# A change to a kernel

A Trainium2 kernel in raw Bass. Each change is traced through the code before it is run; then its result is given, and at the end why.

## The inputs

From the reference program:

~~~python
kernel_name = 'mk_gnn_resnorm_d2_gnn_r8_7d9b43'
_drawn_inputs = setup_inputs
def setup_inputs(seed: int=0):
    np.random.seed(seed)
    _w = jnp.asarray
    def _rec_inputs():
        import jax
        import jax.numpy as jnp
        _gk = jax.random.key(seed)
        x = 0.0001712 + 1 * jax.random.normal(jax.random.fold_in(_gk, 1), (12500, 16), jnp.float32)
        src = jax.random.randint(jax.random.fold_in(_gk, 2), (400000,), 0, 12500, jnp.int32)
        dst = jax.random.randint(jax.random.fold_in(_gk, 3), (400000,), 0, 12500, jnp.int32)
        _o = jnp.argsort(dst, stable=True)
        src = src[_o]
        dst = dst[_o]
        return (x, src, dst)
    x, src, dst = _rec_inputs()
    def _L0_gnn_setup():
        import jax, jax.numpy as jnp
        import numpy as np
        STALK_DIM = 16
        N_NODES = 6250
        N_EDGES = 50000
        HIDDEN = 64
        key = jax.random.key(seed)
        k1, k2, k3, k4 = jax.random.split(key, 4)
        d = STALK_DIM
        x = jax.random.normal(k1, (N_NODES, d), dtype=jnp.float32)
        edge_index = jax.random.randint(k2, (2, N_EDGES), 0, N_NODES, dtype=jnp.int64)
        W1 = jax.random.normal(k3, (HIDDEN, 2 * d), dtype=jnp.float32) * (1.0 / np.sqrt(2 * d))
        b1 = jnp.zeros((HIDDEN,), dtype=jnp.float32)
        W2 = jax.random.normal(k4, (d, HIDDEN), dtype=jnp.float32) * (1.0 / np.sqrt(HIDDEN))
        b2 = jnp.zeros((d,), dtype=jnp.float32)
        return {'x': x, 'edge_index': edge_index, 'W1': W1, 'b1': b1, 'W2': W2, 'b2': b2}
    _L0_gnn_all = _L0_gnn_setup()
    _L0_gnn_in = {k: v for k, v in _L0_gnn_all.items() if k in ('W1', 'b1', 'W2', 'b2')}
    del _L0_gnn_all
    def _L1_gnn_setup():
        import jax, jax.numpy as jnp
        import numpy as np
        key = jax.random.key(seed)
        k1, k2, k3, k4 = jax.random.split(key, 4)
        N, E, D = (12500, 400000, 16)
        x = jax.random.normal(k1, (N, D), dtype=jnp.float32)
        edge_index = jax.random.randint(k2, (2, E), 0, N, dtype=jnp.int64)
        s = 1.0 / np.sqrt(D)
        W1 = jax.random.normal(k3, (D, 16), dtype=jnp.float32) * s
        b1 = jnp.zeros((16,), dtype=jnp.float32)
        W2 = jax.random.normal(k4, (16, 16), dtype=jnp.float32) * s
        b2 = jnp.zeros((16,), dtype=jnp.float32)
        return {'x': x, 'edge_index': edge_index, 'W1': W1, 'b1': b1, 'W2': W2, 'b2': b2}
    _L1_gnn_all = _L1_gnn_setup()
    _L1_gnn_in = {k: v for k, v in _L1_gnn_all.items() if k in ('W1', 'b1', 'W2', 'b2')}
    del _L1_gnn_all
    return {'x': x, 'src': src, 'dst': dst, 'L0_gnn_W1': _L0_gnn_in['W1'], 'L0_gnn_b1': _L0_gnn_in['b1'], 'L0_gnn_W2': _L0_gnn_in['W2'], 'L0_gnn_b2': _L0_gnn_in['b2'], 'L1_gnn_W1': _L1_gnn_in['W1'], 'L1_gnn_b1': _L1_gnn_in['b1'], 'L1_gnn_W2': _L1_gnn_in['W2'], 'L1_gnn_b2': _L1_gnn_in['b2']}
def setup_inputs(seed=0):
    import zlib
    import numpy as np
    out = dict(_drawn_inputs(seed))
    spreads = {'L0_gnn_b1': (0.0, 0.8),
     'L0_gnn_b2': (0.0, 0.53),
     'L1_gnn_b1': (0.0, 0.1),
     'L1_gnn_b2': (0.0, 0.1)}
    factors = {}
    for name, (base, spread) in spreads.items():
        noise = np.random.default_rng([zlib.crc32(name.encode()), seed]).standard_normal(out[name].shape)
        drawn = base * np.exp(spread * noise) if base else spread * noise
        out[name] = jnp.asarray(drawn.astype(out[name].dtype))
    for name, factor in factors.items():
        out[name] = (out[name] * factor).astype(out[name].dtype)
    return out
~~~

## The kernel

This version passes the check below. Parts that the changes do not touch are left out, as marked.

~~~python
import math
import numpy as np
import concourse.bass as bass
import concourse.mybir as mybir
from contextlib import ExitStack
def ceil_div(a, b):
    return -(-a // b)
def gnn_kernel(nc, x, src, dst, mlp_w1, mlp_b1, mlp_w2, mlp_b2, gcn_w1, gcn_b1, gcn_w2, gcn_b2, out):
    F32, I32, BF16, U8 = mybir.dt.float32, mybir.dt.int32, mybir.dt.bfloat16, mybir.dt.uint8
    ALU, ACT, AX = mybir.AluOpType, mybir.ActivationFunctionType, mybir.AxisListType
    P = 128
    N, D = x.shape
# ... lines 13 to 16 left out
    NW = NB // 2
# ... lines 18 to 22 left out
    BANK = 512
# ... lines 24 to 26 left out
    CH = 8
    CPR = WID // CH
# ... lines 29 to 31 left out
    NST = 488
    assert NST * P >= (E + (CH - 1) * ROWS) // CH + ROWS * (NW - 1) + (P - 1) * NW
    LW = 512
    NONE = LW * P
    ZERO = NST * P
    FAR = 1 << 20
    BAD = (1 << 22) - 1
    G = NST // 2
# ... lines 40 to 44 left out
    HALF = NB // 2
# ... lines 46 to 53 left out
    XW = 3 * D
    RW = 3 * D + 2
    ctx = ExitStack()
    with ctx:
        ctx.enter_context(nc.allow_non_contiguous_dma(reason="small transposed weights"))
        def sb(name, shape, dt=F32, of=None):
            return (of or ctx).enter_context(nc.sbuf_tensor(name, shape, dt))
        def sem(name):
            return ctx.enter_context(nc.semaphore(name))
        def dram(name, shape, dt=F32):
            return nc.dram_tensor(name, shape, dt, kind="Internal").ap()
        dst_samples = dram("dst_samples", [P, BLOCKS])
        dst_blocks = dram("dst_blocks", [P * BLOCKS, BLOCK])
        key_rows = dram("key_rows", [EP, P])
        chunk_keys = dram("chunk_keys", [P * CPR, CH])
        dst_wide = dram("dst_wide", [P, WID], BF16)
        xd_rows = dram("xd_rows", [P * CPR, CH * XW])
        src_list = dram("src_list", [NONE, 1])
# ... lines 72 to 79 stand in the diff
        before = sb("before", [P, P])
        first = sb("first", [P, P])
# ... lines 82 to 86 left out
        b1c = sb("b1c", [P, 1])
# ... lines 88 to 98 left out
        src_idx = sb("src_idx", [P, LW], I32)
        dst_idx = sb("dst_idx", [P, LW], I32)
# ... lines 101 to 141 left out
        pb = ExitStack()
# ... lines 143 to 170 left out
        tots = sb("tots", [P, 2, NW], of=pb)
        sts_i = sb("sts_i", [P, 2, NW], I32, of=pb)
        sts = sb("sts", [P, 2, NW + 1], of=pb)
        sts_end = sb("sts_end", [P, 2, NW + 1], of=pb)
        lead = sb("lead", [P, 2, NW + 1], of=pb)
        cums = sb("cums", [P, NW], of=pb)
        shift = sb("shift", [P, 1], of=pb)
        at_src = sb("at_src", [P, NW], of=pb)
# ... lines 179 to 185 stand in the diff
        pad_c = sb("pad_c", [P, 1], of=pb)
        put_pad = sb("put_pad", [P, 1], I32, of=pb)
        val_pad = sb("val_pad", [P, 1], of=pb)
        lists = sb("lists", [P, 2, LW], of=pb)
        list_keep = sb("list_keep", [P, 2, LW], of=pb)
# ... lines 191 to 222 left out
        xs_buf = [sb(f"xs_buf{k}", [P, 2, CH, XW], of=pe_) for k in range(4)]
# ... lines 224 to 229 left out
        hid = sb("hid", [P, 4, BANK], of=pe_)
        refl = [sb(f"refl{k}", [P, 2 * CH, 2, D], of=pe_) for k in range(4)]
# ... lines 232 to 234 left out
        whole = [sb(f"whole{k}", [P, 2 * CH, 2, D], of=pe_) for k in range(2)]
# ... lines 236 to 240 left out
        msg_out = [sb(f"msg_out{k}", [P, 2, 2 * CH, RW], BF16, of=pe_) for k in range(2)]
        rel_st = [sb(f"rel_st{k}", [P, 2 * CH, 2], BF16, of=pe_) for k in range(2)]
        pe_.close()
        pf = ExitStack()
        ctx.enter_context(pf)
        got = [sb(f"got{k}", [P, 2, CH * RW], BF16, of=pf) for k in range(4)]
        lane_hot2 = [sb(f"lane_hotb{k}", [P, 2 * CH, 2 * P], BF16, of=pf) for k in range(2)]
        rel_neg2 = sb("rel_negb", [P, FAR_TILES2], of=pf)
        apart2 = sb("apartb", [P, FAR_TILES2, 2 * P], BF16, of=pf)
# ... lines 250 to 256 stand in the diff
        agg = sb("agg", [P, NB, D], of=pf)
        tmp = sb("tmp", [P, NB, D], of=pf)
        node_xt = sb("node_xt", [P, NG * P], of=pf)
        pf.close()
        ps = ctx.enter_context(nc.psum_tensor("ps", [P, 8 * BANK], F32))
# ... lines 262 to 282 left out
        ps_val = [ps[:, k * BANK:k * BANK + CH * 3 * D].rearrange("p (t c) -> p t c", c=3 * D) for k in range(4)]
# ... lines 284 to 301 left out
        list_zeroed, lists_cleared, none_cleared = sem("list_zeroed"), sem("lists_cleared"), sem("none_cleared")
# ... lines 303 to 319 left out
        xd_got = [sem(f"xd_got{k}") for k in range(4)]
# ... lines 321 to 324 left out
        ph_ready, hid_ready = sem("ph_ready"), sem("hid_ready")
        pv_ready, refl_ready = sem("pv_ready"), sem("refl_ready")
        lhot_ready, msgs_ready, group_done = sem("lhot_ready"), sem("msgs_ready"), sem("group_done")
        msgs_cleared, rest_ready, rel_copied, pieces_copied = sem("msgs_cleared"), sem("rest_ready"), sem("rel_copied"), sem("pieces_copied")
        pacc_ready, acc_added = sem("pacc_ready"), sem("acc_added")
        msg_stored = [sem(f"msg_stored{k}") for k in range(2)]
        got_rows = [sem(f"got_rows{k}") for k in range(4)]
        lhot2_ready = [sem(f"lhot2_ready{l}") for l in range(3)]
        pacc2_ready = [sem(f"pacc2_ready{l}") for l in range(3)]
# ... lines 334 to 338 left out
        val_copied = [sem(f"val_copied{l}") for l in range(2)]
        val_stored = [[sem(f"val_stored{l}_{k}") for k in range(2)] for l in range(2)]
        parts_ready = [sem(f"parts_ready{l}") for l in range(3)]
        nt_in, nt_ready, nt_copied, nh_ready = sem("nt_in"), sem("nt_ready"), sem("nt_copied"), sem("nh_ready")
        key_copied = sem("key_copied")
        xs_used = sem("xs_used")
        neg_ready, apart_ready, far_ready = sem("neg_ready"), sem("apart_ready"), sem("far_ready")
# ... lines 346 to 352 left out
        def later(i, q, n):
            return not isinstance(i, int) or i * 4 + q >= n
# ... lines 355 to 357 left out
        flat = "a b -> (a b)"
        key_v = key_rows.rearrange(flat).rearrange("(p t) -> p t", p=P)
# ... lines 360 to 367 stand in the diff
        N_WEIGHTS = 3 * 4 + 2 + 2 + 2 + 2 + 2 * PER
        MARKS = 2 * NW + 1
        LAST = G // 4 - 1
        p3_done = sem("p3_done")
# ... lines 372 to 374 left out
        def _(sp):
# ... lines 376 to 384 left out
            sp.dma_start(key_v, key_f[:, :]).then_inc(keys_stored, 16)
# ... lines 386 to 394 stand in the diff
            sp.dma_start(dst_wide, dst_perm[:, :, :].rearrange("p j e -> p (j e)")).then_inc(sorted_stored, 16)
            sp.wait_ge(marks_put, 16 * MARKS)
            for l, of in enumerate((src_list, dst_list)):
# ... lines 398 to 400 left out
            def load_wide(row, e):
                sp.dma_start(dw_in[e][:, :], dst_wide_v[bass.ds(row * WID, WID)].partition_broadcast(P)).then_inc(dw_got[e], 16)
# ... lines 403 to 418 left out
            sp.dma_start(turn8_v, turned_8[:, :, :]).then_inc(wide_stored, 16)
# ... lines 420 to 459 stand in the diff
            sp.wait_ge(out_stored, 32)
        @block.gpsimd
        def _(pool):
# ... lines 463 to 486 left out
            def gather(into, table, index):
                return pool.indirect_dma_start(out=into, out_offset=None, in_=table,
                                               in_offset=bass.IndirectOffsetOnAxis(index, 0))
            pool.wait_ge(blocks_stored, 32)
            for s in range(PROBES):
                pool.wait_ge(probe_ready, s + 1)
                for h in range(HALF):
                    at = s % 2 * HALF + h
                    gather(found[:, h, :], dst_samples if s < 2 else dst_blocks, probe_i[:, at:at + 1]).then_inc(found_got, 16)
# ... lines 496 to 499 left out
            for c in range(COLS):
                gather(keys[0][:, c * P:(c + 1) * P], key_rows, seg_idx[:, c:c + 1]).then_inc(seg_got, 16)
            def mark(into, at, value):
                pool.indirect_dma_start(out=into, out_offset=bass.IndirectOffsetOnAxis(at, 0), in_=value, in_offset=None,
                                        bounds_check=NONE - 1, oob_is_err=False).then_inc(marks_put, 16)
            pool.wait_ge(lists_cleared, 32)
# ... lines 506 to 512 stand in the diff
            for s in range(NST):
                if s % 4 == 0:
                    pool.wait_ge(rowx_copied, 2 + s // 4)
                gather(src_key[:, s * CH:(s + 1) * CH], chunk_keys, src_idx[:, s:s + 1]).then_inc(keys_got, 16)
# ... lines 517 to 546 stand in the diff
            w1_t = mlp_w1.rearrange("o f -> f o")
# ... lines 548 to 574 left out
            def root(n):
                act.wait_ge(sqrt_in, n)
# ... lines 577 to 582 stand in the diff
                at = act.value_load(row_at[0:1, bass.ds(row, 1)], min_val=0, max_val=NW * 12 * D)
                act.activation(row_tab[e][:, :], parts[:, bass.ds(at, 12 * D)], ACT.Copy).then_inc(rtab_ready, 1)
            def copy_row(i, e, more=True, warm=True):
# ... lines 586 to 613 left out
            def tables(i, q):
                for h in range(2):
                    at = act.value_load(wide_at[0:1, 0, bass.ds(i * 8 + (2 * q + h), 1)], min_val=0, max_val=NW * 12 * D)
                    last = act.activation(wide_tab[q % 2][:, h, :], parts[:, bass.ds(at, 12 * D)], ACT.Copy)
                last.then_inc(wtab_ready, 1)
            def put_x(i, q):
                s = q % 4
                act.wait_ge(px_ready, i * 4 + (q + 1))
                act.wait_ge(xd_got[s], i * 32 + (32 * (q // 4) + 32))
                pair = pair_x[q % 2][:, :, :].rearrange("p h (t c) -> p h t c", c=2 * D)
                act.activation(pair[:, :, :, 0:D], ps_x[:, :, :, 0:D], ACT.Copy)
                act.activation(xs_buf[s][:, :, :, 2 * D:3 * D], ps_x[:, :, :, D:2 * D], ACT.Copy)
                act.activation(pair[:, :, :, D:2 * D], xs_buf[s][:, :, :, 0:D], ACT.Copy).then_inc(x_ready, 1)
            def copy_rel(i, q):
                if later(i, q, 2):
# ... lines 629 to 637 stand in the diff
                for t in range(FAR_TILES):
                    last = act.activation(apart[:, t, :], iota_b[:, :], ACT.Abs, bias=rel_neg[:, t:t + 1])
                last.then_inc(apart_ready, 1)
                act.wait_ge(apart_ready, i * 4 + (q + 1))
                if later(i, q, 2):
                    act.wait_ge(pacc_ready, i * 4 + (q - 1))
                act.activation(lane_hot[q % 2][:, NEAR:, :], apart[:, :, :], ACT.Relu, scale=-1.0,
                               bias=ones[:, 0:1]).then_inc(far_ready, 1)
            def copy_pieces(i, q):
                s = q % 2
# ... lines 648 to 693 stand in the diff
                for q in range(4):
# ... lines 695 to 702 stand in the diff
            def far_hots2(l, i, q):
                act.activation(rel_neg2[:, :], dst_key[:, bass.ds(i * (8 * CH) + (2 * CH * q + NEAR2), FAR_TILES2), 0], ACT.Copy,
                               scale=-1.0).then_inc(neg2_ready, 1)
                act.wait_ge(neg2_ready, i * 4 + (l * G + q + 1))
                if l > 0 or later(i, q, 1):
                    act.wait_ge(far2_ready, i * 4 + (l * G + q))
                for t in range(FAR_TILES2):
                    last = act.activation(apart2[:, t, :], iota_b[:, :], ACT.Abs, bias=rel_neg2[:, t:t + 1])
                last.then_inc(apart2_ready, 1)
                act.wait_ge(apart2_ready, i * 4 + (l * G + q + 1))
                if later(i, q, 2):
                    act.wait_ge(pacc2_ready[l], i * 8 + (2 * q - 2))
# ... lines 715 to 721 stand in the diff
                               ACT.Copy).then_inc(key_copied, 1)
            act.wait_ge(pacc_ready, G)
            for q in range(4):
                copy_keys(0, q)
                act.wait_ge(key_copied, q + 1)
                far_hots2(0, 0, q)
            with act.Fori(1, G // 4) as i:
                for q in range(4):
                    copy_keys(i, q)
                    act.wait_ge(key_copied, i * 4 + (q + 1))
                    far_hots2(0, i, q)
            root(3)
            for l in range(2):
# ... lines 735 to 740 left out
                def tables2(i, q):
                    for h in range(2):
                        at = act.value_load(wide_at[0:1, 1, bass.ds(i * 8 + (2 * q + h), 1)], min_val=0, max_val=NW * 6 * D)
                        last = act.activation(wide_tab2[q % 2][:, h, :], parts[:, bass.ds(at, 6 * D)], ACT.Copy)
                    last.then_inc(wtab2_ready[l], 1)
                def copy_vals(i, q, ahead=True, warm=True):
                    for h in range(2):
                        act.wait_ge(pval_ready[l], i * 8 + (2 * q + h + 1))
# ... lines 749 to 756 stand in the diff
                    copy_vals(0, q, warm=q >= 2)
                with act.Fori(1, LAST) as i:
# ... lines 759 to 771 left out
        def _(pe):
# ... lines 773 to 848 left out
            def expand(i, q):
                s = q % 2
                pe.wait_ge(whot_ready, i * 4 + (q + 1))
                pe.wait_ge(wtab_ready, i * 4 + (q + 1))
                for h in range(2):
                    for t in range(CH):
                        for half in range(2):
                            for part in range(3):
                                at = (half * 3 + part) * 2 * D
                                e = (h * CH + t) * P
                                last = mm(ps_x[:, h, t, :], wide_hot[s][:, half, e:e + P], wide_tab[s][:, h, at:at + 2 * D],
                                          start=half == part == 0, stop=half == 1 and part == 2)
                last.then_inc(px_ready, 1)
            def collect(i, q):
                s = q % 2
                pe.wait_ge(msgs_ready, i * 4 + (q + 1))
                pe.wait_ge(pieces_copied, i * 4 + (q + 1))
# ... lines 866 to 869 left out
                for h in range(2):
                    for t in range(CH):
                        for half in range(2):
                            last = mm(ps_acc[h][:, half * 3 * D:(half + 1) * 3 * D],
# ... lines 874 to 886 stand in the diff
                for c in range(4):
# ... lines 888 to 897 stand in the diff
                for h in range(2):
                    pe.wait_ge(hid_ready, i * 8 + (2 * q + h + 1))
                    for t in range(CH):
                        at = (2 * h + t // 4) * P
# ... lines 902 to 907 stand in the diff
                for q in range(4):
                    turn(i, q)
            for q in range(4):
                turn(LAST, q, ahead=q < 3)
            for q in range(1, 4):
                collect(LAST, q)
# ... lines 914 to 920 stand in the diff
                        if warm:
# ... lines 922 to 928 stand in the diff
                        last.then_inc(pacc2_ready[l], 1)
                for q in range(4):
                    add_group(0, q, warm=q >= 2)
                with pe.Fori(1, G // 4) as i:
# ... lines 933 to 935 left out
            for l in (1, 2):
# ... lines 937 to 946 left out
                def expand_vals(i, q, warm=True):
# ... lines 948 to 950 left out
                    for h in range(2):
                        if warm:
                            pe.wait_ge(val_copied[l - 1], i * 8 + (2 * q + h - 3))
# ... lines 954 to 966 left out
        def _(dve):
# ... lines 968 to 970 left out
            def step(ins):
                done[0] += 1
                ins.then_inc(dve_done, 1)
                dve.wait_ge(dve_done, base[0] + done[0])
# ... lines 975 to 1002 left out
            def one_hots(e, col):
# ... lines 1004 to 1008 left out
                v.tensor_tensor(hot_hi[e][:, :, :], hi.to_broadcast([P, NB, T]), iota_lo[:, 0:NB, :], ALU.is_equal).then_inc(hot_ready, 1)
# ... lines 1010 to 1130 left out
            v.memset(list_keep[:, :, :], 0.0).then_inc(list_zeroed, 1)
# ... lines 1132 to 1236 left out
            step(v.tensor_tensor(small[0][:, 0:NW], small[0][:, 0:NW], tots[:, 1, :], ALU.subtract))
            step(v.tensor_tensor(small[0][:, 0:NW], lead[:, 1, 0:NW], small[0][:, 0:NW], ALU.subtract))
            step(v.tensor_tensor(small[0][:, 0:NW], small[0][:, 0:NW], row_hot[:, :], ALU.mult))
            step(v.tensor_reduce(shift[:, :], small[0][:, 0:NW], AX.X, ALU.add))
# ... lines 1241 to 1256 stand in the diff
            v.tensor_tensor(put_pad[:, :], pad_c[:, :], small[2][:, 0:1], ALU.add)
            v.memset(val_pad[:, :], float(ZERO + 1)).then_inc(marks_ready, 1)
# ... lines 1259 to 1261 left out
            for c in range(LW // P):
                last = v.tensor_scalar(iota_w[:, c * P:(c + 1) * P], iota_f[:, :], float(c * P), None, ALU.add)
            step(last)
            for l in range(2):
# ... lines 1266 to 1271 stand in the diff
            for l in range(2):
                last = v.tensor_tensor_scan(list_val[:, l, :], list_keep[:, l, :], lists[:, l, :], 0.0, ALU.mult, ALU.add)
# ... lines 1274 to 1293 left out
            for l, (to, top) in enumerate(((src_idx, P * CPR - 1), (dst_idx, ZERO + P - 1))):
                last = v.tensor_scalar(to[:, :].rearrange("p (r c) -> p c r", c=LW // P),
                                       ps_list[l].rearrange("p (c r) -> p c r", r=P), -1.0, float(top), ALU.add, ALU.min)
# ... lines 1297 to 1303 stand in the diff
            v.memset(xd_out[1][:, :, :], 0.0).then_inc(xd_cleared, 1)
            def row_hots(i, e, warm=True):
                dve.wait_ge(dw_got[e], i * 16 + 16)
                if warm:
# ... lines 1308 to 1320 left out
            dve.wait_ge(keys_got, 16 * NST)
# ... lines 1322 to 1329 left out
            v.tensor_tensor(src_rel[:, 0:n].rearrange("p (s c) -> p s c", c=CH), half_i[:, :].rearrange("p (s c) -> p s c", c=CH),
                            wide_base[:, 0:NST].unsqueeze(2).to_broadcast([P, NST, CH]), ALU.subtract).then_inc(rel_ready, 1)
# ... lines 1332 to 1352 left out
            def acc_at(i, q, h, kind):
                return dve.value_load(wide_at[0:1, kind, bass.ds(i * 8 + (2 * q + h), 1)], min_val=0, max_val=NW * 6 * D)
# ... lines 1355 to 1360 left out
            def lane_hots(i, q, piece):
                s, at = q % 2, slice(piece * 4, min(piece * 4 + 4, NEAR))
# ... lines 1363 to 1373 left out
            def turn(i, q, ahead=True, begins=True):
                s, p = q % 2, (q - 1) % 2
                ends, sums = later(i, q, 1), later(i, q, 3)
# ... lines 1377 to 1382 left out
                def put(ins):
                    done[0] += 1
                    ins.then_inc(dve_done, 1)
# ... lines 1386 to 1396 stand in the diff
                if sums:
                    sums_of(i, q - 3, 1, at)
                if ends:
                    dve.wait_ge(xs_used, i * 4 + q)
# ... lines 1401 to 1430 left out
                if ends:
                    need(b4)
                    if later(i, q, 3):
                        dve.wait_ge(pieces_copied, i * 4 + (q - 2))
                    v.tensor_tensor(whole[p][:, :, :, :], mb, pb_, ALU.subtract).then_inc(group_done, 1)
                    lane_hots(i, q - 1, 1)
                if begins:
                    need(a7)
                    v.tensor_tensor(mirr[s][:, :, ::-1, :], xw, pa_, ALU.subtract).then_inc(xs_used, 1)
                if ends:
                    dve.wait_ge(group_done, i * 4 + q)
                    v.tensor_tensor(low[p][:, :, :, :], whole[p][:, :, :, :], top_half(whole[p]), ALU.subtract).then_inc(rest_ready, 1)
# ... lines 1443 to 1449 stand in the diff
                last = v.memset(msg_out[k][:, :, :, :], 0.0)
# ... lines 1451 to 1467 left out
            turn(LAST, 4, ahead=False, begins=False)
            for q in range(2, 4):
                dve.wait_ge(pacc_ready, LAST * 4 + (q + 1))
                for h in range(2):
# ... lines 1472 to 1481 stand in the diff
                    if l == 0:
                        dve.wait_ge(key_copied, i * 4 + (q + 1))
# ... lines 1484 to 1494 stand in the diff
                    last.then_inc(lhot2_ready[l], 1)
                for q in range(4):
                    turn(0, q, warm=q)
                with dve.Fori(1, G // 4) as i:
                    for q in range(4):
                        turn(i, q)
                for h in range(2):
                    dve.wait_ge(pacc2_ready[l], LAST * 8 + (7 + h))
                    add_sums(LAST, 3, h, ps_sum[2 + h], acc2_added[l], 2)
                dve.wait_ge(acc2_added[l], 2 * G)
# ... lines 1505 to 1519 left out
            step(v.tensor_tensor(agg[:, :, :], agg[:, :, :], per_node(dis), ALU.mult))
# ... lines 1521 to 1526 stand in the diff
            for l in (1, 2):
# ... lines 1528 to 1544 left out
                dve.wait_ge(pval_ready[l - 1], 2 * G)
                dve.wait_ge(val_copied[l - 1], 2 * G)
# ... lines 1547 to 1574 left out
~~~

## The check

Each version is built for the chip and then run in the instruction-level simulator with its race detector on. The run must end, and the outputs must be finite and agree with the reference within bounds. A version can fail by a data race, a semaphore race, a deadlock, NaN or inf, wrong values, a read of memory that it has not written, or a refusal by the build. The simulator fills memory that was never written with NaN and refuses most reads of bytes that still belong to an earlier tile.

## Change 1, to the kernel above

~~~diff
--- before.py
+++ after.py
@@ -72,8 +72,7 @@
         dst_list = dram("dst_list", [NONE, 1])
         src_wide = dram("src_wide", [LW, CH * P], BF16)
         src_byte = dram("src_byte", [LW, CH * P], U8)
-        msg_rows = dram("msg_rows", [ZERO + P, CH * RW], BF16)
-        val_rows = dram("val_rows", [ZERO + P, CH * 3 * D], BF16)
+        msg_rows = dram("msg_rows", [ZERO, CH * RW], BF16)
         ident = sb("ident", [P, P])
         ident_b = sb("ident_b", [P, P], BF16)
         ones = sb("ones", [P, P])
@@ -179,7 +178,6 @@
         at_dst = sb("at_dst", [P, NW], of=pb)
         none_at = sb("none_at", [P, NW], of=pb)
         put_src = sb("put_src", [P, NW], I32, of=pb)
-        put_dst = sb("put_dst", [P, NW], I32, of=pb)
         val_src = sb("val_src", [P, NW], of=pb)
         val_dst = sb("val_dst", [P, NW], of=pb)
         pad_f = sb("pad_f", [P, NW + 1], of=pb)
@@ -250,7 +248,7 @@
         sw_in2 = [sb(f"sw_inb{k}", [P, 2 * CH * P], U8, of=pf) for k in range(4)]
         wide_hot2 = [sb(f"wide_hotb{k}", [P, 2, 2 * CH * P], BF16, of=pf) for k in range(2)]
         wide_tab2 = [sb(f"wide_tabb{k}", [P, 2, 6 * D], BF16, of=pf) for k in range(2)]
-        val_out = [sb(f"val_out{k}", [P, 2, CH, 3 * D], BF16, of=pf) for k in range(2)]
+        val_out = [sb(f"val_out{k}", [P, 2, CH, RW], BF16, of=pf) for k in range(2)]
         node_h = sb("node_h", [P, NBP, D], of=pf)
         node_t = sb("node_t", [P, NB, D], of=pf)
         rest_t = sb("rest_t", [P, NB, D], of=pf)
@@ -360,8 +358,7 @@
         dst_wide_v = dst_wide.rearrange(flat)
         src_wide_v = src_wide.rearrange(flat)
         xd_v = xd_rows.rearrange(flat).rearrange("(s e c) -> e s c", e=P, c=COLS * XW)
-        msg_v = msg_rows[0:ZERO, :].rearrange("(s p) c -> p s c", p=P)
-        val_v = val_rows[0:ZERO, :].rearrange("(s p) c -> p s c", p=P)
+        msg_v = msg_rows.rearrange("(s p) c -> p s c", p=P)
         turn_v = src_wide_v.rearrange("(t k p) -> k t p", k=P, p=P)
         src_byte_v = src_byte.rearrange(flat)
         turn8_v = src_byte_v.rearrange("(t k p) -> k t p", k=P, p=P)
@@ -386,9 +383,6 @@
             sp.wait_ge(list_zeroed, 1)
             for to in (src_list, dst_list):
                 sp.dma_start(to.rearrange("(p c) o -> p (c o)", p=P), list_keep[:, 0, :]).then_inc(lists_cleared, 16)
-            zero_b = list_keep[:, :, :].rearrange("p l c -> p (l c)").bitcast(BF16)
-            sp.dma_start(msg_rows[ZERO:ZERO + P, :], zero_b[:, 0:CH * RW]).then_inc(none_cleared, 16)
-            sp.dma_start(val_rows[ZERO:ZERO + P, :], zero_b[:, 0:CH * 3 * D]).then_inc(none_cleared, 16)
             sp.wait_ge(sorted_ready, 1)
             sp.dma_start(chunk_keys.rearrange("(p c) k -> p (c k)", p=P), sorted_keys[:, :]).then_inc(sorted_stored, 16)
             sp.wait_ge(sorted_ready, 2)
@@ -420,40 +414,39 @@
             sp.wait_ge(wide_stored, 32)
             def load_src(to, got_it, g, of=src_wide_v):
                 sp.dma_start(to[:, :], of[bass.ds(g * (2 * CH * P), 2 * CH * P)].partition_broadcast(P)).then_inc(got_it, 16)
-            def store_msgs(i, q):
-                sp.wait_ge(msgs_ready, i * 4 + (q + 1))
-                sp.wait_ge(pieces_copied, i * 4 + (q + 1))
-                sp.dma_start(msg_v[:, bass.ds(i * 8 + 2 * q, 2), :],
-                             msg_out[q % 2][:, 0, :, :].rearrange("p (s t) c -> p s (t c)", s=2)).then_inc(msg_stored[q % 2], 16)
             for q in range(4):
                 load_src(sw_in[q], sw_got[q], q)
             for q in range(4):
                 sp.wait_ge(whot_ready, q + 1)
                 load_src(sw_in[q], sw_got[q], q + 4)
-            store_msgs(0, 0)
             with sp.Fori(1, LAST) as i:
                 for q in range(4):
                     sp.wait_ge(whot_ready, i * 4 + (q + 1))
                     load_src(sw_in[q], sw_got[q], i * 4 + (q + 4))
-                    store_msgs(i, q - 3)
-            for q in range(-3, 4):
-                store_msgs(LAST, q)
+            def load_rows(l, i, q, warm=True):
+                if warm:
+                    sp.wait_ge(pacc2_ready[l], i * 8 + (2 * q - 6))
+                sp.dma_start(got[q][:, :, :], msg_v[:, bass.ds(i * 8 + 2 * q, 2), :]).then_inc(got_rows[q], 16)
+            def load_all(l):
+                for q in range(4):
+                    load_rows(l, 0, q, warm=False)
+                with sp.Fori(1, G // 4) as i:
+                    for q in range(4):
+                        load_rows(l, i, q)
+            sp.wait_ge(p3_done, 1)
+            for k in range(2):
+                sp.wait_ge(msg_stored[k], 32 * (G // 2))
+            load_all(0)
             for l in range(2):
-                def store_vals(i, q):
-                    sp.wait_ge(val_copied[l], i * 8 + (2 * q + 2))
-                    sp.dma_start(val_v[:, bass.ds(i * 8 + 2 * q, 2), :],
-                                 val_out[q % 2][:, :, :, :].rearrange("p s t c -> p s (t c)")).then_inc(val_stored[l][q % 2], 16)
-                if l == 0:
-                    sp.wait_ge(p3_done, 1)
                 for q in range(4):
                     load_src(sw_in2[q], sw2_got[l][q], q, src_byte_v)
                 with sp.Fori(0, LAST) as i:
                     for q in range(4):
                         sp.wait_ge(whot2_ready[l], i * 4 + (q + 1))
                         load_src(sw_in2[q], sw2_got[l][q], i * 4 + (q + 4), src_byte_v)
-                        store_vals(i, q)
-                for q in range(4):
-                    store_vals(LAST, q)
+                for k in range(2):
+                    sp.wait_ge(val_stored[l][k], 32 * (G // 2))
+                load_all(l + 1)
             sp.wait_ge(out_ready, 1)
             sp.dma_start(out[0:(NB - 1) * P, :].rearrange(by_lo, l=P), agg[:, 0:NB - 1, :]).then_inc(out_stored, 16)
             sp.dma_start(out[(NB - 1) * P:N, :], agg[0:TAIL, NB - 1, :]).then_inc(out_stored, 16)
@@ -506,7 +499,7 @@
             pool.wait_ge(marks_ready, 1)
             for b in range(NW):
                 mark(src_list, put_src[:, b:b + 1], val_src[:, b:b + 1])
-                mark(dst_list, put_dst[:, b:b + 1], val_dst[:, b:b + 1])
+                mark(dst_list, put_src[:, b:b + 1], val_dst[:, b:b + 1])
             mark(dst_list, put_pad[:, :], val_pad[:, :])
             pool.wait_ge(sorted_stored, 32)
             pool.wait_ge(idx_ready, 1)
@@ -517,30 +510,33 @@
             for e in range(2):
                 pool.wait_ge(xd_stored[e], 16 * (P // 2))
             pool.wait_ge(wide_stored, 32)
-            for g in range(G):
-                if g >= 4:
-                    pool.wait_ge(xs_used, g - 3)
-                for h in range(2):
-                    gather(xs_buf[g % 4][:, h, :, :].rearrange("p t c -> p (t c)"), xd_rows,
-                           src_idx[:, 2 * g + h:2 * g + h + 1]).then_inc(xd_got[g % 4], 16)
-            def gather_rows(l, table, width):
+            def scatter(index, rows):
+                return pool.indirect_dma_start(out=msg_rows, out_offset=bass.IndirectOffsetOnAxis(index, 0), in_=rows, in_offset=None,
+                                               bounds_check=ZERO - 1, oob_is_err=False)
+            LAG = 7
+            pool.wait_ge(none_cleared, 16 * (NST // 4))
+            for g in range(G + LAG):
+                if g < G:
+                    if g >= 4:
+                        pool.wait_ge(xs_used, g - 3)
+                    for h in range(2):
+                        gather(xs_buf[g % 4][:, h, :, :].rearrange("p t c -> p (t c)"), xd_rows,
+                               src_idx[:, 2 * g + h:2 * g + h + 1]).then_inc(xd_got[g % 4], 16)
+                if g >= LAG:
+                    j = g - LAG
+                    pool.wait_ge(msgs_ready, j + 1)
+                    pool.wait_ge(pieces_copied, j + 1)
+                    for h in range(2):
+                        scatter(dst_idx[:, 2 * j + h:2 * j + h + 1],
+                                msg_out[j % 2][:, 0, h * CH:(h + 1) * CH, :].rearrange("p t c -> p (t c)")).then_inc(msg_stored[j % 2], 16)
+            for l in range(2):
+                for k in range(4):
+                    pool.wait_ge(got_rows[k], 16 * (G // 4) * (l + 1))
                 for g in range(G):
-                    if g >= 4:
-                        pool.wait_ge(pacc2_ready[l], 2 * (g - 4) + 2)
-                        if l == 0:
-                            pool.wait_ge(key_copied, g - 3)
                     for h in range(2):
-                        gather(got[g % 4][:, h, 0:CH * width], table,
-                               dst_idx[:, 2 * g + h:2 * g + h + 1]).then_inc(got_rows[g % 4], 16)
-            pool.wait_ge(p3_done, 1)
-            pool.wait_ge(none_cleared, 32)
-            for k in range(2):
-                pool.wait_ge(msg_stored[k], 16 * (G // 2))
-            gather_rows(0, msg_rows, RW)
-            for l in (1, 2):
-                for k in range(2):
-                    pool.wait_ge(val_stored[l - 1][k], 16 * (G // 2))
-                gather_rows(l, val_rows, 3 * D)
+                        pool.wait_ge(val_copied[l], 2 * g + h + 1)
+                        scatter(dst_idx[:, 2 * g + h:2 * g + h + 1],
+                                val_out[g % 2][:, h, :, :].rearrange("p t c -> p (t c)")).then_inc(val_stored[l][g % 2], 16)
         @block.scalar
         def _(act):
             act.wait_ge(weights_cleared, 1)
@@ -577,6 +573,12 @@
                 act.activation(st[1][:, :], st[0][:, :], ACT.Sqrt).then_inc(sqrt_out, 1)
             root(1)
             root(2)
+            act.wait_ge(list_zeroed, 1)
+            rows_flat = msg_rows.rearrange("(p n) c -> p (n c)", p=P)
+            zero_b = list_keep[:, :, :].rearrange("p l c -> p (l c)").bitcast(BF16)
+            span = 4 * CH * RW
+            for c in range(0, NST * CH * RW, span):
+                act.dma_start(rows_flat[:, c:c + span], zero_b[:, 0:span]).then_inc(none_cleared, 16)
             act.wait_ge(at_ready, 1)
             act.wait_ge(xd_cleared, 1)
             def row_table(row, e):
@@ -629,9 +631,12 @@
                     act.wait_ge(lhot_ready, i * 4 + (q - 1))
                 rel = src_rel[:, bass.ds(i * (8 * CH) + 2 * CH * q, 2 * CH)]
                 act.activation(rel_st[q % 2][:, :, :], rel.unsqueeze(2).to_broadcast([P, 2 * CH, 2]), ACT.Copy).then_inc(rel_copied, 1)
-            def far_hots(i, q):
+            def lane_ends(i, q):
+                if later(i, q, 1):
+                    act.wait_ge(apart_ready, i * 4 + q)
                 act.activation(rel_neg[:, :], src_rel[:, bass.ds(i * (8 * CH) + (2 * CH * q + NEAR), FAR_TILES)], ACT.Copy,
                                scale=-1.0).then_inc(neg_ready, 1)
+            def far_hots(i, q):
                 act.wait_ge(neg_ready, i * 4 + (q + 1))
                 if later(i, q, 1):
                     act.wait_ge(far_ready, i * 4 + q)
@@ -648,46 +653,52 @@
                 act.wait_ge(rest_ready, i * 4 + (q + 1))
                 if later(i, q, 2):
                     act.wait_ge(pacc_ready, i * 4 + (q - 1))
-                    act.wait_ge(msg_stored[s], i * 32 + 16 * (q // 2))
+                    act.wait_ge(msg_stored[s], i * 64 + 32 * (q // 2))
                 else:
                     act.wait_ge(msgs_cleared, 1)
                 act.activation(msg_out[s][:, 0, :, 3 * D], dst_rel[:, bass.ds(i * (8 * CH) + 2 * CH * q, 2 * CH)], ACT.Copy)
                 for c, of in enumerate((whole[s], low[s])):
                     last = act.activation(msg_out[s][:, :, :, c * D:(c + 1) * D].rearrange("p s t c -> p t s c"), top_half(of), ACT.Copy)
                 last.then_inc(pieces_copied, 1)
-            def turn(i, q, ahead=2):
+            def turned_pairs(i, q):
                 act.wait_ge(pt_ready, i * 4 + (q + 1))
                 if later(i, q, 1):
                     act.wait_ge(ph_ready, i * 4 + q)
                 act.activation(xt[:, :], ps_t, ACT.Copy).then_inc(xt_copied, 1)
-                if later(i, q, 3):
-                    copy_pieces(i, q - 3)
-                if ahead > 1:
-                    tables(i, q + 2)
-                if later(i, q, 1):
-                    copy_rel(i, q - 1)
-                act.wait_ge(ph_ready, i * 4 + (q + 1))
-                if later(i, q, 1):
-                    act.wait_ge(pv_ready, i * 4 + q)
-                for h in range(2):
-                    at = slice(h * 2 * P, (h + 1) * 2 * P)
-                    act.activation(hid[:, :, at], ps[:, 0:4 * BANK].rearrange("p (b c) -> p b c", b=4)[:, :, at],
-                                   ACT.Relu, bias=b1c[:, :]).then_inc(hid_ready, 1)
-                if ahead > 0:
-                    put_x(i, q + 1)
-                if later(i, q, 1):
-                    far_hots(i, q - 1)
+            def reflected(i, q):
                 act.wait_ge(pv_ready, i * 4 + (q + 1))
                 if later(i, q, 2):
                     act.wait_ge(xs_used, i * 4 + (q - 1))
                 if later(i, q, 4):
                     act.wait_ge(group_done, i * 4 + (q - 3))
                 of = ps_v.rearrange("p t (s c) -> p t s c", s=2)
-                act.activation(refl[q][:, :, :, :], of, ACT.Copy)
+                act.activation(refl[q % 4][:, :, :, :], of, ACT.Copy)
                 act.activation(sqr[q % 2][:, :, :, :], of, ACT.Square).then_inc(refl_ready, 1)
+            def turn(i, q, ahead=2):
+                if later(i, q, 1):
+                    reflected(i, q - 1)
+                if later(i, q, 3):
+                    copy_pieces(i, q - 3)
+                act.wait_ge(ph_ready, i * 4 + (q + 1))
+                for h in range(2):
+                    at = slice(h * 2 * P, (h + 1) * 2 * P)
+                    act.activation(hid[:, :, at], ps[:, 0:4 * BANK].rearrange("p (b c) -> p b c", b=4)[:, :, at],
+                                   ACT.Relu, bias=b1c[:, :]).then_inc(hid_ready, 1)
+                if ahead > 1:
+                    tables(i, q + 2)
+                if ahead > 0:
+                    put_x(i, q + 1)
+                if later(i, q, 1):
+                    copy_rel(i, q - 1)
+                    lane_ends(i, q - 1)
+                if ahead > 0:
+                    turned_pairs(i, q + 1)
+                if later(i, q, 1):
+                    far_hots(i, q - 1)
             for q in range(2):
                 tables(0, q)
             put_x(0, 0)
+            turned_pairs(0, 0)
             for q in range(4):
                 turn(0, q)
             with act.Fori(1, LAST) as i:
@@ -695,8 +706,10 @@
                     turn(i, q)
             for q in range(4):
                 turn(LAST, q, ahead=3 - q)
+            reflected(LAST, 3)
             copy_pieces(LAST, 1)
             copy_rel(LAST, 3)
+            lane_ends(LAST, 3)
             far_hots(LAST, 3)
             for q in (2, 3):
                 copy_pieces(LAST, q)
@@ -715,7 +728,7 @@
                 act.activation(lane_hot2[q % 2][:, NEAR2:, :], apart2[:, :, :], ACT.Relu, scale=-1.0,
                                bias=ones[:, 0:1]).then_inc(far2_ready, 1)
             def copy_keys(i, q):
-                act.wait_ge(got_rows[q], i * 32 + 32)
+                act.wait_ge(got_rows[q], i * 16 + 16)
                 rel = got[q][:, :, :].rearrange("p h (t c) -> p h t c", c=RW)[:, :, :, 3 * D]
                 to = dst_key[:, bass.ds(i * (8 * CH) + 2 * CH * q, 2 * CH), :]
                 act.activation(to.rearrange("p (h t) k -> p h t k", h=2), rel.unsqueeze(3).to_broadcast([P, 2, CH, 2]),
@@ -749,8 +762,8 @@
                         if h == 1 and ahead:
                             tables2(i, q + 2)
                         if h == 0 and warm:
-                            act.wait_ge(val_stored[l][q % 2], i * 32 + 16 * (q // 2))
-                        act.activation(val_out[q % 2][:, h, :, :], ps_val[q % 2 * 2 + h], ACT.Copy).then_inc(val_copied[l], 1)
+                            act.wait_ge(val_stored[l][q % 2], i * 64 + 32 * (q // 2))
+                        act.activation(val_out[q % 2][:, h, :, 0:3 * D], ps_val[q % 2 * 2 + h], ACT.Copy).then_inc(val_copied[l], 1)
                 for q in range(2):
                     tables2(0, q)
                 for q in range(4):
@@ -874,13 +887,14 @@
                                       lane_hot[s][:, h * CH + t, half * P:(half + 1) * P], msg_out[s][:, 1, h * CH + t, 0:3 * D],
                                       start=t == half == 0, stop=t == CH - 1 and half == 1)
                 last.then_inc(pacc_ready, 1)
-            def turn(i, q, ahead=True):
+            def pairs_turned(i, q):
                 pe.wait_ge(x_ready, i * 4 + (q + 1))
                 if later(i, q, 1):
                     pe.wait_ge(xt_copied, i * 4 + q)
                 for c in range(4):
                     last = nc.tensor.transpose(ps_t[:, c * P:(c + 1) * P], pair_x[q % 2][:, c // 2, c % 2 * P:(c % 2 + 1) * P], ident[:, :])
                 last.then_inc(pt_ready, 1)
+            def turn(i, q, ahead=True):
                 pe.wait_ge(xt_copied, i * 4 + (q + 1))
                 if later(i, q, 1):
                     pe.wait_ge(hid_ready, i * 8 + 2 * q)
@@ -888,10 +902,12 @@
                     rows = slice(c * 2 * D, (c + 1) * 2 * D)
                     last = mm(ps_h[c], w1r[rows, :], xt[rows, :], start=True, stop=True)
                 last.then_inc(ph_ready, 1)
+                if ahead:
+                    expand(i, q + 1)
                 if later(i, q, 3):
                     collect(i, q - 3)
                 if ahead:
-                    expand(i, q + 1)
+                    pairs_turned(i, q + 1)
                 if later(i, q, 1):
                     pe.wait_ge(refl_ready, i * 4 + q)
                 mm(ps_v, top3[:, :], b2p[:, :, :], start=True, stop=False)
@@ -902,6 +918,7 @@
                         last = mm(ps_v[:, h * CH + t, :], hid[:, t % 4, at:at + P], w2c[:, :], start=False, stop=h == 1 and t == CH - 1)
                 last.then_inc(pv_ready, 1)
             expand(0, 0)
+            pairs_turned(0, 0)
             for q in range(4):
                 turn(0, q)
             with pe.Fori(1, LAST) as i:
@@ -914,7 +931,7 @@
             def sums(l):
                 def add_group(i, q, warm=True):
                     s = q % 2
-                    pe.wait_ge(got_rows[q], i * 32 + (l * G * 8 + 32))
+                    pe.wait_ge(got_rows[q], i * 16 + (l * G * 4 + 16))
                     pe.wait_ge(lhot2_ready[l], i * 4 + (q + 1))
                     pe.wait_ge(far2_ready, i * 4 + (l * G + q + 1))
                     for h in range(2):
@@ -922,7 +939,7 @@
                             pe.wait_ge(acc2_added[l], i * 8 + (2 * q + h - 3))
                         for t in range(CH):
                             for half in range(2):
-                                at = t * (RW if l == 0 else 3 * D)
+                                at = t * RW
                                 last = mm(ps_sum[q % 2 * 2 + h][:, half * 3 * D:(half + 1) * 3 * D],
                                           lane_hot2[s][:, h * CH + t, half * P:(half + 1) * P], got[q % 4][:, h, at:at + 3 * D],
                                           start=t == half == 0, stop=t == CH - 1 and half == 1)
@@ -1241,16 +1258,15 @@
             step(v.tensor_tensor(shift[:, :], shift[:, :], ps_fore[:, NW:NW + 1], ALU.add))
             step(v.tensor_scalar(at_dst[:, :], cums[:, :], shift[:, :], None, ALU.add))
             v.tensor_tensor(put_src[:, :], at_src[:, :], none_at[:, :], ALU.add)
-            v.tensor_tensor(put_dst[:, :], at_dst[:, :], none_at[:, :], ALU.add)
             step(v.tensor_scalar(small[1][:, 0:1], lane[:, :], float(CPR), 1.0, ALU.mult, ALU.add))
             v.tensor_scalar(val_src[:, :], rear[:, 0:NW], small[1][:, 0:1], None, ALU.add)
-            v.tensor_scalar(val_dst[:, :], at_src[:, :], 1.0, None, ALU.add)
-            step(v.tensor_scalar(pad_f[:, 0:NW], sts[:, 1, 0:NW], float(P), None, ALU.mult))
-            step(v.tensor_tensor(pad_f[:, 0:NW], pad_f[:, 0:NW], tots[:, 1, :], ALU.is_equal))
+            v.tensor_scalar(val_dst[:, :], at_dst[:, :], 1.0, None, ALU.add)
+            step(v.tensor_scalar(pad_f[:, 0:NW], sts[:, 0, 0:NW], float(P), None, ALU.mult))
+            step(v.tensor_tensor(pad_f[:, 0:NW], pad_f[:, 0:NW], tots[:, 0, :], ALU.is_equal))
             step(v.tensor_scalar(pad_f[:, 0:NW], pad_f[:, 0:NW], float(FAR), None, ALU.mult))
-            step(v.tensor_tensor(pad_f[:, 0:NW], pad_f[:, 0:NW], tots[:, 1, :], ALU.add))
-            v.tensor_copy(pad_f[:, NW:NW + 1], lead[:, 1, NW:NW + 1])
-            step(v.tensor_tensor(pad_f[:, 0:NW], pad_f[:, 0:NW], lead[:, 1, 0:NW], ALU.add))
+            step(v.tensor_tensor(pad_f[:, 0:NW], pad_f[:, 0:NW], tots[:, 0, :], ALU.add))
+            v.tensor_copy(pad_f[:, NW:NW + 1], lead[:, 0, NW:NW + 1])
+            step(v.tensor_tensor(pad_f[:, 0:NW], pad_f[:, 0:NW], lead[:, 0, 0:NW], ALU.add))
             step(v.tensor_tensor(pad_f[:, :], pad_f[:, :], ident[:, 0:NW + 1], ALU.mult))
             step(v.tensor_reduce(pad_c[:, :], pad_f[:, :], AX.X, ALU.add))
             step(v.tensor_scalar(small[2][:, 0:1], lane[:, :], float(NW), float(FAR), ALU.is_gt, ALU.mult))
@@ -1266,6 +1282,7 @@
                 last = v.tensor_scalar(ended[:, l, :], iota_w[:, :], end_c[:, l:l + 1], None, ALU.is_ge)
             last.then_inc(ended_ready, 1)
             dve.wait_ge(lists_loaded, 32)
+            dve.wait_ge(none_cleared, 16 * (NST // 4))
             v.tensor_scalar(list_keep[:, :, :], lists[:, :, :], 0.0, None, ALU.is_equal)
             step(v.tensor_scalar(lists[:, :, :], lists[:, :, :], 1.0, None, ALU.max))
             v.tensor_reduce(list_end[:, 2:4], list_keep[:, :, :], AX.X, ALU.min)
@@ -1297,7 +1314,6 @@
             last.then_inc(idx_ready, 1)
             dve.wait_ge(idx_ready, 1)
             dve.wait_ge(sorted_stored, 32)
-            dve.wait_ge(none_cleared, 32)
             dve.sem_inc(at_ready, 1)
             v.memset(xd_out[0][:, :, :], 0.0)
             v.memset(src_key[:, NST * CH:], 0.0)
@@ -1386,11 +1402,10 @@
                     return done[0]
                 def need(n):
                     dve.wait_ge(dve_done, base[0] + n)
-                if sums:
-                    at = [acc_at(i, q - 3, h, 1) for h in range(2)]
                 if ahead:
                     wide_hot_half(i, q + 2, 0)
                 if sums:
+                    at = [acc_at(i, q - 3, h, 1) for h in range(2)]
                     sums_of(i, q - 3, 0, at)
                 if ahead:
                     wide_hot_half(i, q + 2, 1)
@@ -1443,7 +1458,7 @@
                     lane_hots(i, q - 1, 2)
                     dve.wait_ge(rest_ready, i * 4 + q)
                     if later(i, q, 3):
-                        dve.wait_ge(msg_stored[p], i * 32 + 16 * ((q - 1) // 2))
+                        dve.wait_ge(msg_stored[p], i * 64 + 32 * ((q - 1) // 2))
                     v.tensor_tensor(msg_out[p][:, :, :, 2 * D:3 * D].rearrange("p s t c -> p t s c"), low[p][:, :, :, :],
                                     top_half(low[p]), ALU.subtract).then_inc(msgs_ready, 1)
             for k in range(2):
@@ -1472,10 +1487,9 @@
                     add_sums(LAST, q, h, ps_acc[h], acc_added, 1)
             dve.wait_ge(acc_added, 2 * G)
             for k in range(2):
-                dve.wait_ge(msg_stored[k], 16 * (G // 2))
+                dve.wait_ge(msg_stored[k], 32 * (G // 2))
             dve.sem_inc(p3_done, 2)
             def collect(l):
-                width = RW if l == 0 else 3 * D
                 def turn(i, q, warm=2):
                     s = q % 2
                     rel = dst_key[:, bass.ds(i * (8 * CH) + 2 * CH * q, 2 * CH), :]
@@ -1484,11 +1498,11 @@
                     if warm > 1:
                         dve.wait_ge(pacc2_ready[l], i * 8 + (2 * q - 2))
                     cuts = [0, 5, 9, NEAR2]
-                    if warm > 0:
-                        at = [acc_at(i, q - 1, h, 2) for h in range(2)]
                     for k in range(3):
                         t = slice(cuts[k], cuts[k + 1])
                         last = lanes(lane_hot2[s][:, t, :], rel[:, t, :], t.stop - t.start)
+                        if k == 0 and warm > 0:
+                            at = [acc_at(i, q - 1, h, 2) for h in range(2)]
                         if k < 2 and warm > 0:
                             dve.wait_ge(pacc2_ready[l], i * 8 + (2 * q + k - 1))
                             add_at(i, q - 1, k, at[k], ps_sum[(q - 1) % 2 * 2 + k], acc2_added[l])
@@ -1521,6 +1535,8 @@
             step(v.tensor_tensor(agg[:, :, :], agg[:, :, :], node_x[:, 0:NB, :], ALU.add))
             step(v.tensor_scalar(agg[:, :, :], agg[:, :, :], 0.0, None, ALU.max))
             step(v.tensor_tensor(agg[:, :, :], agg[:, :, :], node_x[:, 0:NB, :], ALU.add))
+            for k in range(2):
+                step(v.memset(val_out[k][:, :, :, :], 0.0))
             step(v.memset(node_h[:, :, :], 0.0))
             step(layernorm(3, node_h[:, 0:NB, :], agg[:, :, :]))
             v.tensor_copy(node_x[:, 0:NB, :], node_h[:, 0:NB, :]).then_inc(nt_in, 1)
~~~

### Trace

1. Hunks in order.
- DRAM: `msg_rows` shrinks to ZERO rows, `val_rows` goes.
- `put_dst` goes; `val_out` widens from 3*D to RW.
- `msg_v` loses its slice, `val_v` goes.
- SP: zero-row stores, `store_msgs` and `store_vals` go; `load_rows`/`load_all` read `msg_v` into `got`.
- Pool: dst marks use `put_src`; row gathers become scatters into `msg_rows` with LAG 7.
- ACT: 122 clearing DMAs; `lane_ends`, `turned_pairs` and `reflected` split out and moved; `msg_stored`, `val_stored` and `got_rows` counts change.
- PE: `pairs_turned` split out, `expand` before `collect`; `got_rows` counts and stride RW.
- DVE: pad arithmetic takes index 0; `none_cleared` wait moves; `acc_at` loads move; `msg_stored` counts; `val_out` memsets.

2. Clearing. NST=488, D=16, RW=50, CH=8. A `msg_rows` row is 400 bf16; `rows_flat` is [128, 195200]. `span` is 1600, giving exactly 122 DMAs = NST//4. `zero_b` has 2*512*2=2048 bf16 per partition, so 1600 fit. ACT waits `list_zeroed`; DVE waits `none_cleared` 16*122 before `v.tensor_scalar(list_keep...)` overwrites the source. Pool waits the same full total before scattering. Only complete totals are waited for, which is the Trainium skill's DMA-page condition for data having landed. No dtype cast occurs, so the ACT queue is legal.

3. Can the earlier DVE wait deadlock? ACT issues the clears after `root(2)`, which needs `sqrt_in` from DVE. If that increment came after `dve.wait_ge(none_cleared, ...)`, a cycle would exist. The increments for roots 1 and 2 are in left-out lines. All printed lines from the index step to `at_ready` contain none, and ACT passes `root(2)` before waiting `at_ready`. Unsettled, without printed evidence of a cycle.

4. Index meaning. Both lists are now marked at `put_src`; dst values are `at_dst + 1`. The scan resets at a mark and adds 1 at every other slot, so a run starting at `at_dst+1` becomes `at_dst, at_dst+1, ...` after the -1. Pads of a source window begin at `lead[:,0]+tots[:,0]` with ZERO+1, so they become ZERO upwards, clamped to ZERO+127. `bounds_check=ZERO - 1` with `oob_is_err=False` drops all of them. Full windows receive FAR and are skipped by `mark`, as needed. MARKS stays 2*NW+1. Destination rows are disjoint, so the repeated-index hazard of the DMA page is not met. Destination pads never scattered to keep the cleared zeros; their key 0 multiplies a zero message.

5. Scatter of messages. Each group gives 2*16=32 on `msg_stored[j%2]`, 122 groups per slot, total 3904 = 32*(G//2), G=244. For group 5, ACT waits 64+0=64, two earlier uses of slot 1 (groups 1, 3). DVE at q=0 of trip i handles group 4i-1 and waits 64i-32 = 32*(2i-1). Correct. The next scatter on a slot needs its new pieces, so no other increment can meet the wait.

6. Does the lag lock up? Gather g needs `xs_used` g-3; scatter g-7 needs msgs and pieces g-6. DVE turn t waits for scatter t-3 before its last message write. That scatter stands at pool trip t+4, after a gather needing `xs_used` t+1. DVE turn t increments `xs_used` at `mirr`, before the `msg_stored` wait, so it can proceed. Pieces t-3 come from ACT turn t, whose slot wait is for scatter t-5, at pool trip t+2, needing `xs_used` t-1: earlier still. Tail trips 244..250 scatter 237..243, and ACT's tail copies all remaining pieces.

7. ACT and PE rotation, group t. PE turn t starts with `xt_copied` t+1, given by ACT `turned_pairs(t)` in turn t-1 (or the prologue). It issues ph, then `expand(t+1)`. Does `expand` overwrite `ps_x` early? `pairs_turned(t)` already waited `x_ready` t+1, and `put_x(t)` increments that after reading `ps_x`: ordered. `collect(t-3)` needs pieces t-2, copied by ACT before it waits ph t+1. `pairs_turned(t+1)` then needs `put_x(t+1)`, dependent only on `expand(t+1)`. `xt` is overwritten after `ph_ready` t+1; `ps_t` after `xt_copied` t+1. No cycle.

8. `hid` lost its direct `pv_ready` wait. In turn t, `reflected(i, q - 1)` waits `pv_ready` for t before the Relu, covering the last read of `hid`. At t=0 there is no prior read. PE still waits `refl_ready` t before rewriting `ps_v`. At q=0 in the loop, `refl[q % 4]` is slot 3 and `sqr[q % 2]` slot 1, matching group 4i-1. `lane_ends` waits the previous `apart_ready` before rewriting `rel_neg`, and `far_hots` waits `neg_ready`. `wide_tab` is rewritten after the earlier `px_ready` wait in `put_x`. The DVE `acc_at` moves keep each `at` before use.

9. Row loads. One DMA of [128,2,400] per group gives 16 on `got_rows[q]`; 61 per layer, 976 = G*4. PE's `i*16 + (l*G*4+16)` and ACT's `i*16+16` agree. Reuse waits 8i+2q-6 = 2(g-4)+2 of `pacc2_ready`. Is the removed `key_copied` wait a race in layer 0? DVE waits `key_copied` before `lhot2_ready`, PE waits that before `pacc2_ready`; ACT's key read is therefore ordered before the overwrite.

10. Values. SP waits 3904 on each `msg_stored` and `val_stored`; pool waits 976*(l+1) on every `got_rows` before overwriting rows. Each direction of DRAM reuse is closed. ACT's `i*64 + 32*(q//2)` counts two scatters per earlier group. Columns 48 and 49 of `val_out` are set by `step(v.memset(val_out...))`; it precedes node values, hence PE's values and ACT's copies. The layers after the first do not copy keys, so zeros there are harmless. PE now strides RW everywhere, matching width 400.

11. SP order. `load_all(0)` precedes the `sw_in2` loads, so the first collection must not need them. Printed DVE layer 0 collection uses `dst_key`, `key_copied` and `pacc2_ready`, not `sw_in2`. The same holds for `load_all(1)` before layer-1 expansion loads; cold rewrites of `sw_in2` follow complete `val_stored`. Left-out lines could prefetch, but none printed does. `got` overlays the earlier phase and SP waits `p3_done` first.

12. Forecast: no printed fault. The riskiest new access is the scatter overwriting `msg_rows`, closed by `pool.wait_ge(got_rows[k], 16 * (G // 4) * (l + 1))` and the following `val_stored` total. The remaining doubt is step 3's unseen `sqrt_in` position. A pass is expected.

Verdict before the run: it passes the check (chance of passing: 79 in 100).

### Result

The version passed the check. It also gave the right result on a Trainium2 chip.

## Why change 1 passed

A near version failed with a data race:

~~~text
RaceCondition: Single-core race (core 0)
WRITE(msg_rows) without proper synchronization with prior op WRITE(msg_rows) that updates msg_stored0 to 3536, but this WRITE only waited on msg_stored0 >= 3520. Both are SDMA packets (numbered per (queue, engine) ring, over the whole run, in the order their producers registered them): prior is packet #1720 on SWDGE queue 0 (qPoolDynamic) engine 15; current is packets on SWDGE queue 0 (qPoolDynamic) engines 0,1,2,3,4,5,6,7,8,9,10,11,12,13,14,15 (#1721 on engine 0): one is a single packet on engine 15 and the other is sprayed over several engines, of which that one is not known to move, alone,  [cut]
[cut]
~~~

From that version to this one (the hunks that bear on the fault; 4 others are left out):

~~~diff
--- before.py
+++ after.py
@@ -73,5 +73,5 @@
         src_wide = dram("src_wide", [LW, CH * P], BF16)
         src_byte = dram("src_byte", [LW, CH * P], U8)
-        msg_rows = dram("msg_rows", [ZERO + P, CH * RW], BF16)
+        msg_rows = dram("msg_rows", [ZERO, CH * RW], BF16)
         ident = sb("ident", [P, P])
         ident_b = sb("ident_b", [P, P], BF16)
@@ -359,5 +359,5 @@
         src_wide_v = src_wide.rearrange(flat)
         xd_v = xd_rows.rearrange(flat).rearrange("(s e c) -> e s c", e=P, c=COLS * XW)
-        msg_v = msg_rows[0:ZERO, :].rearrange("(s p) c -> p s c", p=P)
+        msg_v = msg_rows.rearrange("(s p) c -> p s c", p=P)
         turn_v = src_wide_v.rearrange("(t k p) -> k t p", k=P, p=P)
         src_byte_v = src_byte.rearrange(flat)
@@ -514,5 +512,6 @@
             pool.wait_ge(wide_stored, 32)
             def scatter(index, rows):
-                return pool.indirect_dma_start(out=msg_rows, out_offset=bass.IndirectOffsetOnAxis(index, 0), in_=rows, in_offset=None)
+                return pool.indirect_dma_start(out=msg_rows, out_offset=bass.IndirectOffsetOnAxis(index, 0), in_=rows, in_offset=None,
+                                               bounds_check=ZERO - 1, oob_is_err=False)
             LAG = 7
             pool.wait_ge(none_cleared, 16 * (NST // 4))
~~~

The easiest place to break is the padding in `dst_idx`. Pads start from `ZERO + 1`, lose 1, and are capped at `ZERO + P - 1`, so different scatters carry the same pad indices. `bounds_check=ZERO - 1, oob_is_err=False` drops every one of them; the destination rows that remain are disjoint.

The near version had no bound, and its `msg_rows` had `ZERO + P` rows, so pads were really written into shared spare rows. Its message fits: 3520 is 16 × 220, so the prior write, which brings `msg_stored0` to 3536, is the 221st increment, the `h == 0` scatter of group 220. Before a group's scatters the Pool queue waits for `xs_used`, `msgs_ready` and `pieces_copied`; between the two scatters of one group it waits for nothing. For group 220 these waits imply 3520. For group 221 they already imply 3552, because the gather of that trip needs `xs_used` 225, which the vector engine gives after its own wait for 3552. The current write is likely group 220's other scatter; the message as cut does not name it.

The deciding rule is from the DMA page: nothing orders DMAs across the 16 engines, and the ordering a kernel author has is the completion semaphore. The message applies it to two writes of `msg_rows`. In the near version `msg_v` read only `msg_rows[0:ZERO, :]`, so the spare rows reached no output; its effect on a chip is not run.

The trace in hindsight. Step 4 decided it: "`bounds_check=ZERO - 1` with `oob_is_err=False` drops all of them". Step 12 ranked reuse of `msg_rows` across layers highest; the near run points at pads shared between scatters.

Step 7 is false in "dependent only on `expand(t+1)`": `put_x` also has `act.wait_ge(xd_got[s], ...)`, so it needs the gather of group t+1, which needs `xs_used` t-2. DVE gives that in an earlier turn, so no cycle follows.

Step 3 left open the unseen `sqrt_in` increments and step 11 possible unseen uses of the loads; the completed run settles that neither blocks.

To carry over. When a store in row order becomes an indirect scatter, check where padding indices go: if several scatters can write the same spare row with no completion wait between them, the pads must be dropped or ordered.
